# A change to a kernel

A Trainium2 kernel in raw Bass. Each change is traced through the code before it is run; then its result is given, and at the end why.

## The inputs

From the reference program:

~~~python
kernel_name = 'mk_decoder_preln_d1_seqx_r8_d22f24'
~~~

The reference program's inputs, by name, type and shape:

~~~text
x: float32 [16, 128, 256]
ctx_1024: float32 [16, 128, 128]
fside_BxSx2_0: float32 [16, 128, 2]
L0_attn_q_w: float32 [256, 256]
L0_attn_q_b: float32 [256]
L0_attn_k_w: float32 [16, 256]
L0_attn_k_b: float32 [16]
L0_attn_v_w: float32 [16, 256]
L0_attn_v_b: float32 [16]
L0_attn_o_w: float32 [256, 256]
L0_attn_o_b: float32 [256]
L0_xattn_Wq: float32 [256, 256]
L0_xattn_Wkv: float32 [128, 512]
L0_xattn_Wout: float32 [256, 256]
L0_xattn_bout: float32 [256]
L0_ffn_router_w: float32 [16, 256]
L0_ffn_w_gate: float32 [16, 256, 176]
L0_ffn_w_up: float32 [16, 256, 176]
L0_ffn_w_down: float32 [16, 176, 256]
L0_ffn_sh_gate: float32 [256, 704]
L0_ffn_sh_up: float32 [256, 704]
L0_ffn_sh_down: float32 [704, 256]
L0_ffn_sh_gate_w: float32 [256, 1]
~~~

## The kernel

This version passes the check below. Parts that the changes do not touch are left out, as marked.

~~~python
from contextlib import ExitStack
import concourse.bass as bass
from concourse import mybir
F32 = mybir.dt.float32
F32R = mybir.dt.float32r
BF16 = mybir.dt.bfloat16
I32 = mybir.dt.int32
U32 = mybir.dt.uint32
ALU = mybir.AluOpType
ACT = mybir.ActivationFunctionType
AX = mybir.AxisListType
P = 128
NB = 16
D = 256
KC = D // P
UH = 16
HD_A = 16
HD_B = 8
NH_B = 32
CTX = 128
# ... lines 21 to 27 stand in the diff
TT = 512
NT = TOK // TT
FS = NSH * FE
NCH = -(-FS // P)
UNITS = NCH * NT
# ... lines 33 to 35 left out
NBLK = TOPK * TOK // P + NE - 1
# ... lines 37 to 47 left out
def need(eng, sem, value):
    if isinstance(value, int) and value <= 0:
        return
    eng.wait_ge(sem, value)
def by_strip(row):
    return row.rearrange("p (k i y d) -> p y k i d", k=2, i=4, y=2)
def prepare(nc, io, g, tmp):
    early = ExitStack()
    def sb(name, shape, dt=F32):
        return tmp.enter_context(nc.sbuf_tensor(name, shape, dt))
# ... lines 58 to 72 left out
    trig = g["trig"]
    x, s1, mid, acc = g["x"], g["s1"], g["mid"], g["acc"]
# ... lines 75 to 77 left out
    wT_done, wT_out, turned, trig_done = (sem(n) for n in ("wT_done", "wT_out", "turned", "trig_done"))
# ... lines 79 to 84 left out
    def sync(sp):
# ... lines 86 to 88 left out
        for i, name in enumerate(("k_w", "v_w", "router_w")):
            sp.dma_start(kvr_nat[0:UH, i], io[name]).then_inc(kv_in, 16)
# ... lines 91 to 100 left out
    def scalar(act):
        act.wait_ge(cleared, 2)
        act.dma_start(bias_row[:, 0:D], io["q_b"].rearrange("(a n) -> a n", a=1)).then_inc(row_in, 16)
        act.dma_start(bias_row[:, D:D + P].rearrange("a (i z) -> a i z", i=4)[:, :, 0:HD_A],
                      io["k_b"].rearrange("(a r d) -> a r d", a=1, r=1).broadcast_to([1, 4, HD_A])).then_inc(row_in, 16)
# ... lines 106 to 110 left out
    def scalar_trig(act):
        act.wait_ge(turned, 7)
        nc.scalar.activation(trig[:].rearrange("p s b f -> p (s b f)"), ang[:].rearrange("p s b f -> p (s b f)"),
# ... lines 114 to 133 left out
    def vector(dve):
# ... lines 135 to 140 left out
        nc.vector.tensor_copy(vb_heads[:].rearrange("p (h d) -> p h d", d=HD_A),
                              vb_row[:].unsqueeze(1).broadcast_to([1, P // HD_A, HD_A])).then_inc(turned_row, 1)
# ... lines 143 to 149 left out
        small = mid[:, 0:192].rearrange("p (w k n) -> p w k n", w=3, k=KC)
        for k in range(KC):
            nc.vector.tensor_copy(g["wkT"][:, k, :].rearrange("p (i z) -> p i z", i=4)[:, :, 0:HD_A],
                                  small[:, 0, k, 0:HD_A].unsqueeze(1).broadcast_to([P, 4, HD_A])).then_inc(wT_out, 1)
# ... lines 154 to 157 left out
        nc.vector.tensor_copy(vb_wide[:], acc[:, 3:4].broadcast_to([P, P])).then_inc(turned_row, 1)
# ... lines 159 to 164 left out
    def vector_trig(dve):
        dve.wait_ge(pos_in, 16)
        av = ang[:].rearrange("p s b (c f) -> p s b c f", f=2)
        nc.vector.tensor_copy(av[:, 0, :, :, 0], pos[:]).then_inc(turned, 1)
        nc.vector.tensor_scalar(av[:, 0, :, :, 1], pos[:], FREQ1, None, ALU.mult).then_inc(turned, 1)
        dve.wait_ge(turned, 2)
        af = ang[:].rearrange("p s b f -> p s (b f)")
        nc.vector.tensor_scalar(af[:, 1, :], af[:, 0, :], 3.141592653589793 / 2, None, ALU.add).then_inc(turned, 1)
        dve.wait_ge(turned, 3)
        nc.vector.tensor_scalar(turns[:], af, 1 / (2 * 3.141592653589793), ROUND, ALU.mult, ALU.add).then_inc(turned, 1)
        dve.wait_ge(turned, 4)
        nc.vector.tensor_scalar(turns[:], turns[:], ROUND, None, ALU.subtract).then_inc(turned, 1)
        dve.wait_ge(turned, 5)
        a1, t1 = (v.rearrange("p s b f -> p (s b f)") if v is not turns else v for v in (ang[:], turns))
        tf = turns[:].rearrange("p s n -> p (s n)")
        nc.vector.scalar_tensor_tensor(a1, tf, -TWO_PI_HI, a1, ALU.mult, ALU.add).then_inc(turned, 1)
        dve.wait_ge(turned, 6)
        nc.vector.scalar_tensor_tensor(a1, tf, -TWO_PI_LO, a1, ALU.mult, ALU.add).then_inc(consts, 1)
        dve.wait_ge(consts, 3)
        nc.vector.tensor_scalar(a1, a1, PI_IN, -PI_IN, ALU.min, ALU.max).then_inc(turned, 1)
    def vector_later(dve):
# ... lines 186 to 188 left out
        nc.vector.tensor_copy(gather, parts[:, :, :, 0:HD_B + 1]).then_inc(permuted, 1)
        dve.wait_ge(wb_in, 48)
        for part in range(2):
            for k in range(KC):
                nc.vector.tensor_copy(g["wqB"][:, k, part, :].rearrange("p (i f x) -> p i f x", i=4, f=4),
                                      wq_nat[:, k, :].rearrange("p (i x f c) -> p c i f x", i=4, x=8, f=4)[:, part]).then_inc(permuted, 1)
            nc.vector.tensor_copy(g["wkB"][:, part, :].rearrange("p (i f x) -> p i f x", i=4, f=4),
                                  g["wkv"][:, 0:D].rearrange("p (i x f c) -> p c i f x", i=4, x=8, f=4)[:, part]).then_inc(permuted, 1)
    def tensor(pe):
# ... lines 198 to 204 left out
        for w in range(3):
            for k in range(KC):
                n = NE + 1 if w == 2 else UH
                last = nc.tensor.transpose(mid[:, 64 * w + 32 * k:64 * w + 32 * k + n], kvr_nat[0:n, w, P * k:P * k + P], ident[0:n, 0:n])
# ... lines 209 to 229 left out
def self_attention(nc, g, tmp):
    def sb(name, shape, dt=F32):
        return tmp.enter_context(nc.sbuf_tensor(name, shape, dt))
    def sem(name):
        return tmp.enter_context(nc.semaphore(name))
    x, s1, s2, mid, acc = g["x"], g["s1"], g["s2"], g["mid"], g["acc"]
    SL, VS = 4, 8
    trig, wide, rope = g["trig"], g["wide"], g["rope"]
    qa = sb("a_q", [P, SL, 4, P])
    ka = sb("a_k", [P, SL, P])
# ... lines 240 to 245 left out
    mx = sb("a_mx", [P, 2, P])
    mT = sb("a_mT", [UH, 2, P])
# ... lines 248 to 250 left out
    rc = sb("a_rc", [P, UH])
    o = sb("a_o", [P, 2, D])
    oT = sb("a_oT", [P, 2, KC, P])
    stack_in = [sem(f"stack_in{i}") for i in range(SL)]
    mrow_in = [sem(f"mrow_in{i}") for i in range(2)]
    (init, ln_stats, ln_aggr, eps_done, rstd_done, xn_done, trx_done, xnT_done, proj_done, qkv_out, ob_added, s1_done, max_done,
     mT_done, mT_out, s2_done, exp_done, causal_done, pv_done, sums_out, tb_done, rc_done, o_normed, trO_done, oT_done, out_done,
     x_added, widened, tab_done, tab_out) = (sem("a_" + n) for n in (
        "init", "ln_stats", "ln_aggr", "eps_done", "rstd_done", "xn_done", "trx_done", "xnT_done", "proj_done", "qkv_out", "ob_added",
# ... lines 260 to 275 stand in the diff
        return s2[:, i // 2, i % 2, :]
    def sync(sp, c):
        b = c + 1
        if there(b):
            sp.wait_ge(mT_out, b + 1)
            sp.dma_start(qa[HD_A:P:32, b % SL], mT[:, b % 2, :]).then_inc(mrow_in[b % 2], 16)
        b = c + 4
        if there(b):
            sp.wait_ge(qkv_out, b + 1)
            for i in range(4):
                sp.dma_start(qa[32 * i:32 * i + HD_A, b % SL, 2:4, :], qa[32 * i + HD_A:32 * i + 32, b % SL, 0:2, :]).then_inc(stack_in[b % SL], 16)
    def gpsimd(pool, c):
        for u in range(2):
            if there(c):
                pool.wait_ge(exp_done, 2 * c + u + 1)
# ... lines 291 to 294 left out
        if there(b):
            pool.wait_ge(ln_aggr, b + 1)
            nc.gpsimd.tensor_tensor(rstd[:, b % 2, 0:1], mv[:, b % 2, 1:2], g["ln_eps"][:, 0:1], ALU.add).then_inc(eps_done, 1)
            pool.wait_ge(eps_done, b + 1)
            nc.gpsimd.tensor_tensor(rstd[:, b % 2, 1:2], rstd[:, b % 2, 0:1], g["ln_pow"][:, 0:1], ALU.pow).then_inc(rstd_done, 1)
        b = c + 6
        if there(b):
            pool.wait_ge(xn_done, b + 1)
# ... lines 303 to 305 left out
    def vector(dve, c):
        h = c + 2
        if there(h):
            need(dve, mT_done, h - 1)
            dve.wait_ge(s1_done, h + 1)
            nc.vector.tensor_reduce(mx[:, h % 2, 0:8], s2[:, 0].rearrange("p a (n k) -> p (a n) k", n=4), AX.X, ALU.max).then_inc(max_done, 1)
            nc.vector.tensor_reduce(mx[:, h % 2, 8:16], s1[:].rearrange("p a (n k) -> p (a n) k", n=4), AX.X, ALU.max).then_inc(max_done, 1)
        b = c - 2
        if there(b):
            dve.wait_ge(out_done, b + 1)
            dve.wait_ge(ob_added, b + 1)
            nc.vector.tensor_tensor(x[:, b, :], s2[:, 1, 1, D:2 * D], x[:, b, :], ALU.add).then_inc(x_added, 1)
        b = c - 1
        if there(b):
# ... lines 320 to 325 left out
            nc.vector.tensor_tensor(o[:, b % 2, :].rearrange("p (i g d) -> p i g d", i=4, g=4), pv[:, :, :, 0:HD_A],
                                    rcv.unsqueeze(3).broadcast_to([P, 4, 4, HD_A]), ALU.mult).then_inc(o_normed, 1)
        b = c + 7
        if there(b):
            if b in (0, 4):
                dve.wait_ge(g["x_in"][b // 4], (16, 48)[b // 4])
            nc.vector.bn_stats(stats[:, b % 2, :], x[:, b, :]).then_inc(ln_stats, 1)
            dve.wait_ge(ln_stats, b + 1)
            need(dve, rstd_done, b - 1)
            nc.vector.bn_aggr(mv[:, b % 2, :], stats[:, b % 2, :]).then_inc(ln_aggr, 1)
        b = c + 6
        if there(b):
            dve.wait_ge(rstd_done, b + 1)
            need(dve, trx_done, b - 1)
            nc.vector.tensor_scalar(xn[:, b % 2, :], x[:, b, :], mv[:, b % 2, 0:1], rstd[:, b % 2, 1:2],
                                    ALU.subtract, ALU.mult).then_inc(xn_done, 1)
        for n in tables(c + 1):
            need(dve, tab_done, n - 1)
# ... lines 344 to 350 stand in the diff
            if there(c):
                act.wait_ge(s2_done, c + 1)
                need(act, pv_done, c - 1)
                nc.scalar.activation(pt[:, c % 2, u].rearrange("p h q -> p (h q)"), s2[:, u].rearrange("p a n -> p (a n)"),
                                     ACT.Exp, scale=HD_A ** -0.5).then_inc(exp_done, 1)
        exps(c, 0)
        b = c + 1
        if there(b):
# ... lines 359 to 361 left out
            nc.scalar.copy(mT[:, b % 2, :], s1[0:UH, 0, 0:P]).then_inc(mT_out, 1)
        exps(c, 1)
        b = c - 1
        if there(b):
            act.wait_ge(pv_done, b + 1)
            need(act, tb_done, b)
# ... lines 368 to 374 stand in the diff
            nc.scalar.copy(oT[:, b % 2].rearrange("p k t -> p (k t)"), s2[:, 1, 1, 0:D]).then_inc(oT_done, 1)
        b = c + 5
        if there(b):
            act.wait_ge(trx_done, b + 1)
            need(act, proj_done, b - 1)
            nc.scalar.copy(xnT[:, b % 2].rearrange("p k t -> p (k t)"), s2[:, 1, 0, 0:D]).then_inc(xnT_done, 1)
        b = c + 4
        if there(b):
            act.wait_ge(proj_done, b + 1)
            need(act, s2_done, b - SL + 1)
            need(act, pv_done, b - VS + 1)
            if b == 0:
                act.wait_ge(init, 1)
                act.wait_ge(g["ready"]["wT_out"], 9)
            for k in range(KC):
                nc.scalar.activation(qa[:, b % SL, k, :], mid[:, P * k:P * k + P], ACT.Identity, bias=g["qkb"][:, k:k + 1])
            nc.scalar.activation(ka[:, b % SL, :], mid[:, 2 * P:3 * P], ACT.Identity, bias=g["qkb"][:, 2:3])
            nc.scalar.copy(v[:, b % VS, 0:HD_A], mid[:, 3 * P:3 * P + HD_A]).then_inc(qkv_out, 1)
    def tensor(pe, c):
        def shifted(b):
            if not there(b):
                return
            pe.wait_ge(mrow_in[b % 2], 16 * (b // 2 + 1))
            pe.wait_ge(max_done, 2 * upto(b + 1) - 1)
            need(pe, exp_done, 2 * b)
# ... lines 400 to 406 stand in the diff
            last.then_inc(s2_done, 1)
        def turn_max(b):
# ... lines 409 to 420 stand in the diff
                                            pt[:, b % 2, n // 2, 4 * (n % 2) + 2 * half:4 * (n % 2) + 2 * half + 2, :], start=True, stop=True)
            last.then_inc(pv_done, 1)
        def scores(b, c):
            if not there(b):
                return
            pe.wait_ge(stack_in[b % SL], 16 * 4 * (b // SL + 1))
# ... lines 427 to 429 left out
            if there(c):
                pe.wait_ge(exp_done, 2 * c + 1)
            if b == 0:
                pe.wait_ge(g["ready"]["wT_out"], 11)
            need(pe, max_done, 2 * b)
            need(pe, mT_out, b)
            for q in range(4):
                for i in range(4):
                    rows, part = slice(32 * i, 32 * i + 32), slice(32 * q, 32 * q + 32)
                    nc.tensor.matmul(first_bank(i)[part, :], g["identb"][rows, rows],
                                     g["mask_s"][rows, q, :].unsqueeze(1).broadcast_to([32, 4, P]), start=True, stop=False)
            for n in range(4):
                for i in range(4):
                    rows = slice(32 * i, 32 * i + HD_A)
                    last = nc.tensor.matmul(first_bank(i)[:, P * n:P * n + P], qa[rows, b % SL, n, :], ka[rows, b % SL, :], start=False, stop=(n == 3))
            last.then_inc(s1_done, 1)
        shifted(c)
        turn_max(c + 1)
        values(c - 1)
# ... lines 449 to 454 stand in the diff
        scores(c + 2, c)
        b = c - 2
        if there(b):
# ... lines 458 to 463 stand in the diff
        b = c + 5
        if there(b):
            pe.wait_ge(xn_done, b + 1)
            if there(c):
                pe.wait_ge(exp_done, 2 * c + 2)
            need(pe, xnT_done, b)
            for k in range(KC):
                last = nc.tensor.transpose(s2[:, 1, 0, P * k:P * k + P], xn[:, b % 2, P * k:P * k + P], g["ident"][:])
            last.then_inc(trx_done, 1)
# ... lines 473 to 479 left out
        if there(b):
            pe.wait_ge(oT_done, b + 1)
            for k in range(KC):
                last = nc.tensor.matmul(s2[:, 1, 1, D:2 * D], oT[:, b % 2, k, :], g["woT"][:, k, :], start=(k == 0), stop=(k == KC - 1))
            last.then_inc(out_done, 1)
        b = c + 4
        if there(b):
# ... lines 487 to 492 stand in the diff
                for k in range(KC):
                    nc.tensor.matmul(mid[:, P * m:P * m + P], g["wqT"][:, k, P * m:P * m + P], xnT[:, b % 2, k, :],
                                     start=(k == 0), stop=(k == KC - 1))
            for k in range(KC):
                nc.tensor.matmul(mid[:, 2 * P:3 * P], g["wkT"][:, k, :], xnT[:, b % 2, k, :], start=(k == 0), stop=(k == KC - 1))
            for k in range(KC):
                last = nc.tensor.matmul(mid[:, 3 * P:3 * P + HD_A], xnT[:, b % 2, k, :], g["wvT"][:, k, :], start=(k == 0), stop=(k == KC - 1))
            last.then_inc(proj_done, 1)
    return sync, gpsimd, vector, scalar, tensor
def cross_attention(nc, io, g, before, tmp):
    def sb(name, shape, dt=F32):
        return tmp.enter_context(nc.sbuf_tensor(name, shape, dt))
    def sem(name):
        return tmp.enter_context(nc.semaphore(name))
    x, s1, s2, mid, acc = g["x"], g["s1"], g["s2"], g["mid"], g["acc"]
    NH = 2 * NB
    SL = 4
    GW = 8 * (HD_B + 1)
    qk = sb("b_qk", [P, SL, 8, 2, P])
    rot = sb("b_rot", [P, 2, 2, 2, P])
    by_cos = sb("b_by_cos", [P, 2, 2, P])
    by_sin = sb("b_by_sin", [P, 2, 2, P])
# ... lines 515 to 521 left out
    mx = sb("b_mx", [P, 2, P])
    mT = sb("b_mT", [NH_B, 2, P])
    pt = sb("b_pt", [P, 2, 2, 8, P])
    sums = sb("b_sums", [P, 512])
    rc = sb("b_rc", [P, NH_B])
    o = sb("b_o", [P, 2, D])
    oT = sb("b_oT", [P, 2, KC, P])
# ... lines 529 to 545 stand in the diff
        return (c + 1) // 2 if c % 2 and -1 <= c < NH - 1 else None
    def first_bank(i):
        return s2[:, 0, i, :] if i < 2 else s1[:, i - 2, :]
    def second_bank(i):
        return s2[:, i // 2, i % 2, :]
    def sync(sp, c):
        b = batch(c + 8)
        if b is not None:
            need(sp, trx_done, b - 1)
            sp.dma_start(ctx[:, b % 2, :], io["ctx"][b]).then_inc(ctx_in[b % 2], 16)
        b = turned(c)
        if b is not None:
            sp.wait_ge(mT_out, b + 1)
            sp.dma_start(qk[HD_B:P:32, b % SL, :, 0, :], mT[:, b % 2, :]).then_inc(mrow_in[b % 2], 16)
# ... lines 560 to 565 stand in the diff
                    sp.dma_start(qk[32 * i + 4 * part:32 * i + 4 * part + 4, b % SL], rot[32 * i:32 * i + 32, b % 2, part]).then_inc(qk_in[b % SL], 16)
    def gpsimd(pool, c):
        b = batch(c + 8)
        if b is not None:
            pool.wait_ge(ln_aggr, b + 1)
            nc.gpsimd.tensor_tensor(rstd[:, b % 2, 0:1], mv[:, b % 2, 1:2], g["ln_eps"][:, 0:1], ALU.add).then_inc(eps_done, 1)
            pool.wait_ge(eps_done, b + 1)
            nc.gpsimd.tensor_tensor(rstd[:, b % 2, 1:2], rstd[:, b % 2, 0:1], g["ln_pow"][:, 0:1], ALU.pow).then_inc(rstd_done, 1)
        b = batch(c + 5)
        if b is not None:
            pool.wait_ge(cos_done, b + 1)
            pool.wait_ge(sin_done, b + 1)
            if b >= 2:
                pool.wait_ge(qk_in[(b - 2) % SL], STACK * ((b - 2) // SL + 1))
            nc.gpsimd.tensor_tensor(rot[:, b % 2, 0], by_cos[:, 0], by_sin[:, 1], ALU.subtract).then_inc(rot_done, 1)
            nc.gpsimd.tensor_tensor(rot[:, b % 2, 1], by_cos[:, 1], by_sin[:, 0], ALU.add).then_inc(rot_done, 1)
        b = batch(c + 7)
        if b is not None:
            pool.wait_ge(xn_done, b + 1)
            nc.gpsimd.tensor_tensor(x[:, b, :], x[:, b, :], g["ob"][:, 1, :], ALU.add).then_inc(ob_added, 1)
    def vector(dve, c):
        b = batch(c - 4)
        if b is not None:
            dve.wait_ge(out_done, b + 1)
            dve.wait_ge(ob_added, b + 1)
            nc.vector.tensor_tensor(x[:, b, :], mid[:, 0:D], x[:, b, :], ALU.add).then_inc(x_added, 1)
        b = batch(c + 8)
        if b is not None:
            dve.wait_ge(before["x_added"], b + 1)
            nc.vector.bn_stats(stats[:, b % 2, :], x[:, b, :]).then_inc(ln_stats, 1)
            dve.wait_ge(ln_stats, b + 1)
            need(dve, rstd_done, b - 1)
            nc.vector.bn_aggr(mv[:, b % 2, :], stats[:, b % 2, :]).then_inc(ln_aggr, 1)
        b = batch(c + 5)
# ... lines 600 to 605 stand in the diff
        b = batch(c + 7)
        if b is not None:
            dve.wait_ge(rstd_done, b + 1)
            need(dve, trx_done, b - 1)
            nc.vector.tensor_scalar(xn[:, b % 2, :], x[:, b, :], mv[:, b % 2, 0:1], rstd[:, b % 2, 1:2],
                                    ALU.subtract, ALU.mult).then_inc(xn_done, 1)
        h = c + 3
        if half(h):
            need(dve, mT_done, h // 2 - 1)
            dve.wait_ge(s1_done, h + 1)
            rows = mx[:, (h // 2) % 2, 0:NH_B].rearrange("p (i u n) -> p u i n", i=4, u=2)[:, h % 2]
            nc.vector.tensor_reduce(rows[:, 0:2], s2[:, 0].rearrange("p a (n k) -> p a n k", n=4), AX.X, ALU.max).then_inc(max_done, 1)
            nc.vector.tensor_reduce(rows[:, 2:4], s1[:].rearrange("p a (n k) -> p a n k", n=4), AX.X, ALU.max).then_inc(max_done, 1)
        b = batch(c - 2)
        if b is not None:
            dve.wait_ge(tb_done, b + 1)
            need(dve, trO_done, b - 1)
            pv = acc[:].rearrange("p (i n) -> p i n", i=4)[:, :, 0:GW].rearrange("p i (h w) -> p i h w", w=HD_B + 1)
            rcv = rc[:].rearrange("p (i h) -> p i h", i=4)
            nc.vector.reciprocal(rcv, pv[:, :, :, HD_B]).then_inc(rc_done, 1)
            dve.wait_ge(rc_done, b + 1)
            nc.vector.tensor_tensor(o[:, b % 2, :].rearrange("p (i h d) -> p i h d", i=4, h=8), pv[:, :, :, 0:HD_B],
                                    rcv.unsqueeze(3).broadcast_to([P, 4, 8, HD_B]), ALU.mult).then_inc(o_normed, 1)
    def scalar(act, c):
        def exps(c, u):
            if half(c):
                act.wait_ge(s2_done, c + 1)
                need(act, pv_done, c - 1)
                nc.scalar.activation(pt[:, c % 2, u].rearrange("p h q -> p (h q)"), s2[:, u].rearrange("p a n -> p (a n)"),
                                     ACT.Exp, scale=HD_B ** -0.5).then_inc(exp_done, 1)
        exps(c, 0)
        b = turned(c)
        if b is not None:
# ... lines 639 to 641 left out
            nc.scalar.copy(mT[:, b % 2, :], s1[0:NH_B, 0, 0:P]).then_inc(mT_out, 1)
        exps(c, 1)
        b = batch(c - 2)
        if b is not None:
            act.wait_ge(pv_done, 2 * b + 2)
            need(act, tb_done, b)
            nc.scalar.copy(sums[:], acc[:]).then_inc(sums_out, 1)
        b = batch(c + 2)
# ... lines 650 to 656 stand in the diff
                                      s2[:, 1, 0, 0:D].rearrange("p (i u n d) -> p u i n d", i=4, u=2, n=4)[:, u])
            last.then_inc(v_out, 1)
        b = batch(c - 3)
        if b is not None:
            act.wait_ge(trO_done, b + 1)
            nc.scalar.copy(oT[:, b % 2].rearrange("p k t -> p (k t)"), s2[:, 1, 1, 0:D]).then_inc(oT_done, 1)
        b = batch(c + 7)
        if b is not None:
            act.wait_ge(trx_done, b + 1)
            nc.scalar.copy(xcT[:, b % 4].rearrange("p k t -> p (k t)"), s2[:, 1, 0, 0:3 * P]).then_inc(xcT_done, 1)
    def tensor(pe, c):
# ... lines 668 to 675 stand in the diff
            need(pe, v_out, min((h + 1) // 2, NB - 1) + 1)
            need(pe, xcT_done, min((h + 6) // 2, NB - 1) + 1)
            need(pe, oT_done, (h - 4) // 2 + 1)
            for n in range(4):
                for i in range(4):
                    rows = slice(32 * i, 32 * i + HD_B + 1)
# ... lines 682 to 700 stand in the diff
                for n in range(4):
                    last = nc.tensor.matmul(acc[VW * n:VW * n + VW, P * i:P * i + P], v[:, b % 2, i, u, n, :], pt[:, u, i // 2, 4 * (i % 2) + n, :],
                                            start=(u == 0 and i == 0), stop=(u == 1 and i == 3))
            last.then_inc(pv_done, 1)
        def scores(h, c):
            if not half(h):
                return
# ... lines 708 to 717 stand in the diff
                pe.wait_ge(exp_done, 2 * c + 1)
            for n in range(4):
                for i in range(4):
                    pair = qk[32 * i:32 * i + HD_B, b % SL, 4 * u + n]
# ... lines 722 to 728 stand in the diff
        if b is not None:
# ... lines 730 to 735 stand in the diff
            pe.wait_ge(sums_out, b + 1)
            for i in range(4):
                last = nc.tensor.matmul(acc[:, P * i:P * i + GW], sums[:, P * i:P * i + P], g["gather"][:], start=True, stop=True)
            last.then_inc(tb_done, 1)
        b = batch(c + 6)
# ... lines 741 to 748 stand in the diff
                for k in range(KC):
                    nc.tensor.matmul(mid[:, 2 * P * part:2 * P * part + P], g["wqB"][:, k, part, :], xcT[:, b % 4, k, :], start=(k == 0), stop=(k == KC - 1))
                last = nc.tensor.matmul(mid[:, 2 * P * part + P:2 * P * part + 2 * P], g["wkB"][:, part, :], xcT[:, b % 4, KC, :], start=True, stop=True)
            last.then_inc(proj_done, 1)
        b = batch(c - 3)
        if b is not None:
# ... lines 755 to 760 stand in the diff
        b = batch(c + 7)
        if b is not None:
            pe.wait_ge(xn_done, b + 1)
# ... lines 764 to 772 stand in the diff
            nc.tensor.transpose(s2[:, 1, 0, 2 * P:3 * P], ctx[:, b % 2, :], g["ident"][:]).then_inc(trx_done, 1)
        b = batch(c - 3)
# ... lines 775 to 780 stand in the diff
    return sync, gpsimd, vector, scalar, tensor
def attention(nc, io, g, tmp):
    ready = prepare(nc, io, g, tmp)
    own = self_attention(nc, g, tmp)
# ... lines 785 to 803 stand in the diff
        @block.gpsimd
        def _(pool):
            ready["gpsimd"](pool)
# ... lines 807 to 819 stand in the diff
            nc.vector.memset(b["mx"][:], 0.0)
            ready["vector"](dve)
            for t in range(first, last + 1):
                step(dve, 2, t)
                if t == -5:
# ... lines 825 to 830 left out
        def _(act):
            ready["scalar"](act)
            for t in range(first, last + 1):
# ... lines 834 to 837 left out
        def _(pe):
            ready["tensor"](pe)
            for t in range(first, last + 1):
# ... lines 841 to 843 left out
def mixture(nc, io, g, out, tmp):
    def sb(name, shape, dt=F32):
        return tmp.enter_context(nc.sbuf_tensor(name, shape, dt))
    def sem(name):
        return tmp.enter_context(nc.semaphore(name))
    x, ident, s1, s2, last2 = g["x"], g["ident"], g["s1"], g["s2"], g["last2"]
    BT = TT // P
# ... lines 851 to 902 left out
    table = sb("table", [P, 2 * NBLK])
# ... lines 904 to 928 left out
    (ln_stats, ln_aggr, eps_done, rstd_done, xn_done, trx_done, x_full, x_hi, x_lo, lgT_done, lgT_out, logit_done) = (sem("m_" + n) for n in (
        "ln_stats", "ln_aggr", "eps_done", "rstd_done", "xn_done", "trx_done", "x_full", "x_hi", "x_lo", "lgT_done", "lgT_out", "logit_done"))
# ... lines 931 to 946 left out
    def gate_up(part, q, n):
        return sgu[:, :, part, 2 * P * q:2 * P * q + 2 * n].rearrange("p k (w n) -> p w k n", w=2)
    def rows_of(u):
        return FS - P * (NCH - 1) if u % NCH == NCH - 1 else P
    with nc.Block() as block:
        @block.sync
        def _(sp):
# ... lines 954 to 958 left out
            def experts(first, n):
                for w, name in enumerate(("w_gate", "w_up")):
                    for k in range(KC):
                        col = 2 * FE * k + FE * w
                        sp.dma_start(wx[:, first:first + n, col:col + FE], io[name][first:first + n, P * k:P * k + P, :].rearrange("e p i -> p e i")).then_inc(w_in, 16)
                sp.dma_start(wx[0:FD, first:first + n, 4 * FE:4 * FE + D], io["w_down"][first:first + n, 0:FD, :].rearrange("e p n -> p e n")).then_inc(w_in, 16)
                sp.dma_start(wx[0:FD, first:first + n, 4 * FE + D:WXW], io["w_down"][first:first + n, FD:FE, :].rearrange("e p n -> p e n")).then_inc(w_in, 16)
            for n in range(NR):
                sp.wait_ge(xn_done, n + 1)
# ... lines 968 to 988 left out
        def _(pool):
# ... lines 990 to 1000 left out
            for n in range(NR):
                four = slice(BT * n, BT * n + BT)
                pool.wait_ge(ln_aggr, BT * n + BT)
                nc.gpsimd.tensor_tensor(rstd[:, 0, four], mv[:, four, 1], g["ln_eps"][:, 0:1].broadcast_to([P, BT]), ALU.add).then_inc(eps_done, 1)
                pool.wait_ge(eps_done, n + 1)
                nc.gpsimd.tensor_tensor(rstd[:, 1, four], rstd[:, 0, four], g["ln_pow"][:, 0:1].broadcast_to([P, BT]), ALU.pow).then_inc(rstd_done, 1)
# ... lines 1007 to 1014 left out
            def product(u):
# ... lines 1016 to 1018 left out
                nc.gpsimd.tensor_tensor(h[0:r, u % 2, :], h[0:r, u % 2, :], sg[0:r, u % 2, :], ALU.mult).then_inc(h_done, 1)
# ... lines 1020 to 1040 left out
        def _(act):
            def split_hi(q):
# ... lines 1043 to 1045 left out
                nc.scalar.copy(gate_up(0, q, n), raw_gu[:, :, :, P * q:P * q + n]).then_inc(w_hi, 1)
            for n in range(NR):
# ... lines 1048 to 1050 left out
                for a in range(2):
                    act.wait_ge(trx_done, 2 * n + a + 1)
                    src = s1[:, a, :].rearrange("p (i k t) -> p i k t", i=2, k=KC)
                    nc.scalar.copy(xf[:, :, 2 * P * a:2 * P * a + 2 * P].rearrange("p k (i t) -> p i k t", i=2), src).then_inc(x_full, 1)
                    nc.scalar.copy(xhi[n][:, :, 2 * P * a:2 * P * a + 2 * P].rearrange("p k (i t) -> p i k t", i=2), src).then_inc(x_hi, 1)
# ... lines 1056 to 1060 left out
                nc.scalar.copy(lgT, s2[0:NE + 1, 0, 0, :]).then_inc(lgT_out, 1)
            def unit_out(u):
# ... lines 1063 to 1068 left out
                src = s1[r:2 * r, u % 2, :] if packed(u) else s2[0:r, u % 2, 0, :]
                nc.scalar.copy(h[0:r, u % 2, :], src).then_inc(up_out, 1)
# ... lines 1071 to 1077 left out
            for i in range(NBLK + 3):
                if i < NBLK:
                    act.wait_ge(xt_done, i + 1)
                    need(act, gu_done, i - 1)
                    nc.scalar.copy(xT[:, i % 2, :], s1[:, i % 2, 0:D]).then_inc(xt_out, 1)
# ... lines 1083 to 1088 left out
                if 0 <= n:
# ... lines 1090 to 1092 left out
                    nc.scalar.copy(ys[:, n % RING, :], last2[:, n % 2, 0:D]).then_inc(y_out, 1)
# ... lines 1094 to 1096 left out
        def _(dve):
            nc.vector.memset(pr[:, :, NE:NE + 4], -1.0).then_inc(r_dve, 1)
            def moments(n):
                for b in range(BT * n, BT * n + BT):
                    nc.vector.bn_stats(stats[:, b, :], x[:, b, :]).then_inc(ln_stats, 1)
                dve.wait_ge(ln_stats, BT * n + BT)
                for b in range(BT * n, BT * n + BT):
                    nc.vector.bn_aggr(mv[:, b, :], stats[:, b, :]).then_inc(ln_aggr, 1)
            def normalised(n):
                dve.wait_ge(rstd_done, n + 1)
                need(dve, trx_done, 2 * (n - 1))
                if n >= 2:
                    dve.wait_ge(xn_stored[n % 2], 16)
                for i in range(BT):
                    b = BT * n + i
                    last = nc.vector.tensor_scalar(xn[:, n % 2, i, :], x[:, b, :], mv[:, b, 0:1], rstd[:, 1, b:b + 1], ALU.subtract, ALU.mult)
                last.then_inc(xn_done, 1)
# ... lines 1114 to 1138 left out
            wide = lambda a: a.unsqueeze(2).broadcast_to([P, NB, NE])
            flat = lambda a: a.rearrange("p b e -> p (b e)")
            dve.wait_ge(logit_done, NR)
            nc.vector.tensor_reduce(red[:, 0, :], lps, AX.X, ALU.max).then_inc(ln_stats, 1)
            dve.wait_ge(ln_stats, NB + 1)
# ... lines 1144 to 1147 left out
            then(nc.vector.tensor_tensor(pr[:, :, 0:NE], pr[:, :, 0:NE], wide(red[:, 1, :]), ALU.mult))
# ... lines 1149 to 1158 left out
            then(nc.vector.tensor_tensor_scan(flat(nth[:]), flat(resets[:]), flat(chosen[:, 0:NB, :]), 0.0, ALU.mult, ALU.add))
            then(nc.vector.tensor_tensor(nth[:], nth[:], chosen[:, 0:NB, :], ALU.mult))
# ... lines 1161 to 1164 left out
            then(nc.vector.tensor_tensor_scan(ends[:], resets[:, 0, :], padded[:], 0.0, ALU.mult, ALU.add))
            then(nc.vector.tensor_tensor(starts[:], ends[:], padded[:], ALU.subtract))
            then(nc.vector.tensor_tensor(slot[:], ranks[:, 0:NB * NE].rearrange("p (b e) -> p b e", b=NB),
                                         starts[:].unsqueeze(1).broadcast_to([P, NB, NE]), ALU.add))
            for j in range(TOPK):
                then(nc.vector.scalar_tensor_tensor(pick[:], nth[:], float(j + 1), slot[:], ALU.is_equal, ALU.mult))
# ... lines 1171 to 1179 left out
            def shared_out(t):
                dve.wait_ge(down_done, NCH * (t + 1))
                for i in range(BT):
                    b = BT * t + i
                    last = nc.vector.scalar_tensor_tensor(x[:, b, :], s2[:, i // 2, 1, D * (i % 2):D * (i % 2) + D], red[:, 3, b:b + 1], x[:, b, :],
                                                          ALU.mult, ALU.add)
# ... lines 1186 to 1189 left out
            for grp in range(TOPK * NB // HC):
# ... lines 1191 to 1193 left out
                nc.vector.tensor_tensor(rows_hot, iota_b[:].unsqueeze(1).broadcast_to([P, HC, P]),
                                        row_of[:, here].unsqueeze(2).broadcast_to([P, HC, P]), ALU.is_equal)
# ... lines 1196 to 1198 left out
                nc.vector.tensor_scalar(blocks_hot[:, :, 1, :], blocks_hot[:, :, 1, :], lane[:, 0:1], None, ALU.mult).then_inc(hot_done, 1)
# ... lines 1200 to 1212 left out
            for i in range(1, NBLK + 2):
                n = i - 1
                if n < NBLK:
                    dve.wait_ge(silu_e, n + 1)
                    need(dve, ht_done, n - 1)
                    nc.vector.tensor_tensor(hb[:, n % 2, 0:FE], s2[:, n % 2, 0, FE:2 * FE], sb_gate[:, n % 2, :], ALU.mult).then_inc(h_e, 1)
# ... lines 1219 to 1245 left out
        def _(pe):
            def transposes(n):
                pe.wait_ge(xn_done, n + 1)
                need(pe, x_hi, 2 * n)
                for a in range(2):
# ... lines 1251 to 1253 left out
                    last.then_inc(trx_done, 1)
# ... lines 1255 to 1268 left out
            def hidden(u):
# ... lines 1270 to 1285 left out
                for w, ps, done in ((0, s1[0:r, u % 2, :], gate_done), (1, s2[0:r, u % 2, 0, :], up_done)):
# ... lines 1287 to 1293 left out
                    last.then_inc(done, 1)
# ... lines 1295 to 1377 left out
def build(nc, io, out):
    with ExitStack() as ctx:
        def sb(name, shape, dt=F32):
            return ctx.enter_context(nc.sbuf_tensor(name, shape, dt))
        g = {
# ... lines 1383 to 1386 left out
            "s1": ctx.enter_context(nc.psum_tensor("s1", [P, 2, 512], F32)),
            "s2": ctx.enter_context(nc.psum_tensor("s2", [P, 2, 2, 512], F32)),
# ... lines 1389 to 1432 left out
~~~

## The check

Each version is built for the chip and then run in the instruction-level simulator with its race detector on. The run must end, and the outputs must be finite and agree with the reference within bounds. A version can fail by a data race, a semaphore race, a deadlock, NaN or inf, wrong values, a read of memory that it has not written, or a refusal by the build. The simulator fills memory that was never written with NaN and refuses most reads of bytes that still belong to an earlier tile.

## Change 1, to the kernel above

~~~diff
--- before.py
+++ after.py
@@ -21,7 +21,7 @@
 EPS = 1e-5
 MASKED = -1e30
 VW = 32
-BEHIND = 19
+LAG = 6
 NE, TOPK, FE = 16, 4, 176
 NSH = 4
 TOK = NB * P
@@ -260,16 +260,19 @@
         "s1_done", "max_done", "mT_done", "mT_out", "s2_done", "exp_done", "causal_done", "pv_done", "sums_out", "tb_done", "rc_done",
         "o_normed", "trO_done", "oT_done", "out_done", "x_added", "widened", "tab_done", "tab_out"))
     FIRST, LAST = -7, NB + 1
-    g["self"] = {"init": init, "mx": mx, "v": v, "exp_done": exp_done, "x_added": x_added, "xnT_done": xnT_done, "qkv_out": qkv_out,
-                 "max_done": max_done, "mT_out": mT_out, "o_normed": o_normed, "steps": (FIRST, LAST)}
     def there(b):
         return 0 <= b < NB
     def upto(b):
-        return min(b, NB - 1) + 1
-    def crossed(t):
-        return (t - 1 - BEHIND + 7) // 2 + 1
+        return max(min(b, NB - 1) + 1, 0)
+    g["self"] = {"init": init, "mx": mx, "v": v, "exp_done": exp_done, "x_added": x_added, "xnT_done": xnT_done, "qkv_out": qkv_out,
+                 "max_done": max_done, "mT_out": mT_out, "o_normed": o_normed, "oT_done": oT_done, "tab_out": tab_out,
+                 "upto": upto, "steps": (FIRST, LAST)}
+    def crossed(c):
+        return 2 * (c - 1 - LAG)
     def tables(c):
         return (c - 1,) if 1 <= c <= 8 else ()
+    def table(n):
+        return 1 - n % 2, n // 2
     def first_bank(i):
         return s2[:, 0, i, :] if i < 2 else s1[:, i - 2, :]
     def second_bank(i):
@@ -344,7 +347,8 @@
             if n == 0:
                 dve.wait_ge(g["ready"]["trig_done"], 1)
             for strip in range(4):
-                src = trig[:, n // 4, 4 * (n % 4):4 * (n % 4) + 4, :].unsqueeze(3).broadcast_to([P, 4, 4, 8])
+                part, four = table(n)
+                src = trig[:, part, 4 * four:4 * four + 4, :].unsqueeze(3).broadcast_to([P, 4, 4, 8])
                 nc.vector.tensor_copy(wide[:, n % 2, :, 32 * strip:32 * strip + 32].rearrange("p b (f x) -> p b f x", x=8), src).then_inc(widened, 1)
     def scalar(act, c):
         def exps(c, u):
@@ -368,7 +372,8 @@
             nc.scalar.copy(sums[:], acc[:]).then_inc(sums_out, 1)
         for n in tables(c):
             act.wait_ge(tab_done, n + 1)
-            nc.scalar.copy(rope[:, n // 4, 4 * (n % 4):4 * (n % 4) + 4, :].rearrange("p b t -> p (b t)"), mid).then_inc(tab_out, 1)
+            part, four = table(n)
+            nc.scalar.copy(rope[:, part, 4 * four:4 * four + 4, :].rearrange("p b t -> p (b t)"), mid).then_inc(tab_out, 1)
         b = c - 2
         if there(b):
             act.wait_ge(trO_done, b + 1)
@@ -400,7 +405,12 @@
             pe.wait_ge(xnT_done, upto(b + 4))
             need(pe, oT_done, b - 2)
             need(pe, x_added, b - 2)
-            need(pe, g["cross"]["xcT_done"], crossed(b))
+            cross = g["cross"]
+            need(pe, cross["max_done"], 2 * cross["halves"](crossed(b) + 3) - 1)
+            need(pe, cross["exp_done"], 2 * cross["halves"](crossed(b)))
+            need(pe, cross["v_out"], cross["upto"](crossed(b) + 2))
+            need(pe, cross["xcT_done"], cross["upto"](crossed(b) + 6))
+            need(pe, cross["oT_done"], cross["upto"](crossed(b) - 4))
             for i in range(4):
                 rows = slice(32 * i, 32 * i + HD_A + 1)
                 last = nc.tensor.matmul(second_bank(i), ka[rows, b % SL, :], qa[rows, b % SL], start=True, stop=True)
@@ -409,12 +419,14 @@
             if not there(b):
                 return
             pe.wait_ge(max_done, 2 * b + 2)
+            need(pe, g["cross"]["max_done"], 2 * g["cross"]["halves"](crossed(b - 1) + 3))
             nc.tensor.matmul(s1[:, 0, 0:P], mx[:, b % 2, :], g["nident"][:], start=True, stop=True).then_inc(mT_done, 1)
         def values(b):
             if not there(b):
                 return
             pe.wait_ge(causal_done, 2 * b + 2)
             need(pe, o_normed, b)
+            need(pe, g["cross"]["o_normed"], g["cross"]["upto"](crossed(b + 1) - 2))
             for half in range(2):
                 for n in range(4):
                     last = nc.tensor.matmul(acc[VW * n:VW * n + VW, 2 * P * half:2 * P * half + 2 * P], v[:, b % VS, :],
@@ -449,6 +461,7 @@
         for n in tables(c):
             pe.wait_ge(widened, 4 * n + 4)
             pe.wait_ge(qkv_out, upto(c + 3))
+            need(pe, g["cross"]["sin_done"], g["cross"]["upto"](crossed(c) + 6))
             for q in range(4):
                 last = nc.tensor.transpose(mid[:, P * q:P * q + P], wide[:, n % 2, q, :], g["ident"][:])
             last.then_inc(tab_done, 1)
@@ -458,6 +471,8 @@
             pe.wait_ge(o_normed, b + 1)
             if there(c):
                 pe.wait_ge(exp_done, 2 * c + 2)
+            need(pe, g["cross"]["exp_done"], 2 * g["cross"]["halves"](crossed(c)))
+            need(pe, g["cross"]["oT_done"], g["cross"]["upto"](crossed(c) - 4))
             for k in range(KC):
                 last = nc.tensor.transpose(s2[:, 1, 1, P * k:P * k + P], o[:, b % 2, P * k:P * k + P], g["ident"][:])
             last.then_inc(trO_done, 1)
@@ -487,6 +502,8 @@
             pe.wait_ge(xnT_done, b + 1)
             need(pe, qkv_out, b)
             need(pe, tab_out, min(c, 8))
+            need(pe, g["cross"]["sin_done"], g["cross"]["upto"](crossed(c) + 6))
+            need(pe, g["cross"]["x_added"], g["cross"]["upto"](crossed(c) - 4))
             if b == 0:
                 pe.wait_ge(g["ready"]["wT_out"], 9)
             for m in range(2):
@@ -529,17 +546,25 @@
     qk_in = [sem(f"qk_in{i}") for i in range(SL)]
     mrow_in = [sem(f"b_mrow_in{i}") for i in range(2)]
     ctx_in = [sem(f"ctx_in{i}") for i in range(2)]
-    (zeroed, init, ln_stats, ln_aggr, eps_done, rstd_done, xn_done, trx_done, xcT_done, proj_done, cos_done, sin_done, rot_done,
+    (zeroed, init, v_init, ln_stats, ln_aggr, eps_done, rstd_done, xn_done, trx_done, xcT_done, proj_done, cos_done, sin_done, rot_done,
      ob_added, vp_done, v_out, s1_done, max_done, mT_done, mT_out, s2_done, exp_done, pv_done, sums_out, tb_done, rc_done,
      o_normed, trO_done, oT_done, out_done, x_added) = (sem("b_s_" + n) for n in (
-        "zeroed", "init", "ln_stats", "ln_aggr", "eps_done", "rstd_done", "xn_done", "trx_done", "xcT_done", "proj_done", "cos_done",
+        "zeroed", "init", "v_init", "ln_stats", "ln_aggr", "eps_done", "rstd_done", "xn_done", "trx_done", "xcT_done", "proj_done", "cos_done",
         "sin_done", "rot_done", "ob_added", "vp_done", "v_out", "s1_done", "max_done", "mT_done", "mT_out", "s2_done", "exp_done",
         "pv_done", "sums_out", "tb_done", "rc_done", "o_normed", "trO_done", "oT_done", "out_done", "x_added"))
     FIRST, LAST = -8, NH + 2
     STACK = 16 * 8
-    g["cross"] = {"init": init, "zeroed": zeroed, "mx": mx, "qk": qk, "v": v, "xcT_done": xcT_done, "steps": (FIRST, LAST)}
     def half(h):
         return 0 <= h < NH
+    def halves(h):
+        return max(min(h, NH - 1) + 1, 0)
+    def upto(n):
+        return max(min(n // 2, NB - 1) + 1, 0)
+    def beside(c):
+        return (c + 1) // 2 + LAG
+    g["cross"] = {"init": init, "zeroed": zeroed, "v_init": v_init, "mx": mx, "qk": qk, "v": v, "max_done": max_done, "exp_done": exp_done,
+                  "v_out": v_out, "xcT_done": xcT_done, "oT_done": oT_done, "o_normed": o_normed, "sin_done": sin_done, "x_added": x_added,
+                  "halves": halves, "upto": upto, "steps": (FIRST, LAST)}
     def batch(n):
         return n // 2 if n % 2 == 0 and 0 <= n < NH else None
     def turned(c):
@@ -560,6 +585,8 @@
         b = batch(c + 5)
         if b is not None:
             need(sp, s2_done, 2 * (b - SL) + 2)
+            if b < SL:
+                sp.wait_ge(init, b + 1)
             for part in range(2):
                 sp.wait_ge(rot_done, 2 * b + part + 1)
                 for i in range(4):
@@ -600,6 +627,7 @@
         if b is not None:
             dve.wait_ge(proj_done, b + 1)
             need(dve, rot_done, 2 * b)
+            dve.wait_ge(before["tab_out"], 2 * (b // 4) + 2)
             for table, dst, done in ((1, by_cos, cos_done), (0, by_sin, sin_done)):
                 nc.vector.tensor_tensor(dst[:].rearrange("p a w t -> p (a w) t"), mid[:].rearrange("p (a t) -> p a t", a=4),
                                         g["rope"][:, table, b, :].unsqueeze(1).broadcast_to([P, 4, P]), ALU.mult).then_inc(done, 1)
@@ -650,7 +678,7 @@
         if b is not None:
             act.wait_ge(vp_done, b + 1)
             if b == 0:
-                act.wait_ge(init, 6)
+                act.wait_ge(v_init, 2)
             need(act, pv_done, 2 * b - 2)
             for u in range(2):
                 last = nc.scalar.copy(v[:, b % 2, :, u, :, UH * u:UH * u + HD_B],
@@ -668,8 +696,12 @@
         def shifted(h):
             if not half(h):
                 return
-            if h == 0:
-                pe.wait_ge(before["x_added"], NB)
+            own = beside(h)
+            need(pe, before["max_done"], 2 * before["upto"](own + 2) - 1)
+            need(pe, before["exp_done"], 2 * before["upto"](own))
+            need(pe, before["xnT_done"], before["upto"](own + 5))
+            need(pe, before["oT_done"], before["upto"](own - 2))
+            need(pe, before["x_added"], before["upto"](own - 2))
             pe.wait_ge(mrow_in[(h // 2) % 2], 16 * (h // 4 + 1))
             pe.wait_ge(max_done, 2 * min(h + 2, NH - 1) + 1)
             need(pe, exp_done, 2 * h)
@@ -682,19 +714,20 @@
                     pair = qk[rows, (h // 2) % SL, 4 * (h % 2) + n]
                     last = nc.tensor.matmul(second_bank(i)[:, P * n:P * n + P], pair[:, 1, :], pair[:, 0, :], start=(n == 0), stop=(n == 3))
             last.then_inc(s2_done, 1)
-        def turn_max(b):
+        def turn_max(b, c):
             if b is None:
                 return
             pe.wait_ge(max_done, 4 * b + 4)
+            need(pe, before["max_done"], 2 * before["upto"](beside(c) + 2))
+            need(pe, before["mT_out"], before["upto"](beside(c) + 1))
             nc.tensor.matmul(s1[:, 0, 0:P], mx[:, b % 2, :], g["nident"][:], start=True, stop=True).then_inc(mT_done, 1)
         def values(h):
             if not half(h):
                 return
             b, u = h // 2, h % 2
-            if h == 0:
-                pe.wait_ge(before["o_normed"], NB)
             pe.wait_ge(exp_done, 2 * h + 2)
             if u == 0:
+                need(pe, before["o_normed"], before["upto"](beside(h + 1) - 1))
                 need(pe, o_normed, b)
                 pe.wait_ge(v_out, b + 1)
             for i in range(4):
@@ -708,10 +741,9 @@
             b, u = h // 2, h % 2
             if u == 0:
                 pe.wait_ge(qk_in[b % SL], STACK * (b // SL + 1))
-            if h == 0:
-                pe.wait_ge(before["exp_done"], 2 * NB)
-                pe.wait_ge(before["max_done"], 2 * NB)
-                pe.wait_ge(before["mT_out"], NB)
+            need(pe, before["exp_done"], 2 * before["upto"](beside(c)))
+            need(pe, before["max_done"], 2 * before["upto"](beside(c) + 2))
+            need(pe, before["mT_out"], before["upto"](beside(c) + 1))
             need(pe, max_done, 2 * h)
             need(pe, mT_out, h // 2)
             if half(c):
@@ -722,7 +754,7 @@
                     last = nc.tensor.matmul(first_bank(i)[:, P * n:P * n + P], pair[:, 0, :], pair[:, 1, :], start=(n == 0), stop=(n == 3))
             last.then_inc(s1_done, 1)
         shifted(c)
-        turn_max(turned(c))
+        turn_max(turned(c), c)
         values(c - 1)
         scores(c + 3, c)
         b = batch(c + 2)
@@ -730,6 +762,8 @@
             if half(c):
                 pe.wait_ge(exp_done, 2 * c + 2)
             pe.wait_ge(xcT_done, min((c + 6) // 2, NB - 1) + 1)
+            need(pe, before["exp_done"], 2 * before["upto"](beside(c)))
+            need(pe, before["xnT_done"], before["upto"](beside(c) + 5))
             nc.tensor.matmul(s2[:, 1, 0, 0:D], xcT[:, b % 4, KC, :], g["wkv"][:, D:2 * D], start=True, stop=True).then_inc(vp_done, 1)
         b = batch(c - 2)
         if b is not None:
@@ -741,8 +775,9 @@
         if b is not None:
             pe.wait_ge(xcT_done, b + 1)
             need(pe, x_added, (c - 4) // 2 + 1)
+            need(pe, before["qkv_out"], before["upto"](beside(c) + 4))
+            need(pe, before["tab_out"], min(beside(c), 8))
             if b == 0:
-                pe.wait_ge(before["qkv_out"], NB)
                 pe.wait_ge(g["ready"]["permuted"], 7)
                 pe.wait_ge(g["ready"]["wb_in"], 48)
             for part in range(2):
@@ -755,6 +790,8 @@
             pe.wait_ge(o_normed, b + 1)
             if half(c):
                 pe.wait_ge(exp_done, 2 * c + 2)
+            need(pe, before["oT_done"], before["upto"](beside(c) - 2))
+            need(pe, before["x_added"], before["upto"](beside(c) - 2))
             for k in range(KC):
                 last = nc.tensor.transpose(s2[:, 1, 1, P * k:P * k + P], o[:, b % 2, P * k:P * k + P], g["ident"][:])
             last.then_inc(trO_done, 1)
@@ -764,9 +801,8 @@
             pe.wait_ge(ctx_in[b % 2], 16 * (b // 2 + 1))
             if half(c):
                 pe.wait_ge(exp_done, 2 * c + 2)
-            if c < 0:
-                pe.wait_ge(before["exp_done"], 2 * min(c + BEHIND + 1, NB))
-                pe.wait_ge(before["xnT_done"], NB)
+            need(pe, before["exp_done"], 2 * before["upto"](beside(c)))
+            need(pe, before["xnT_done"], before["upto"](beside(c) + 5))
             need(pe, v_out, min((c + 1) // 2, NB - 1) + 1)
             for k in range(KC):
                 nc.tensor.transpose(s2[:, 1, 0, P * k:P * k + P], xn[:, b % 2, P * k:P * k + P], g["ident"][:])
@@ -775,6 +811,7 @@
         if b is not None:
             pe.wait_ge(oT_done, b + 1)
             pe.wait_ge(sin_done, min((c + 5) // 2, NB - 1) + 1)
+            need(pe, before["qkv_out"], before["upto"](beside(c) + 4))
             for k in range(KC):
                 last = nc.tensor.matmul(mid[:, 0:D], oT[:, b % 2, k, :], g["wout"][:, k, :], start=(k == 0), stop=(k == KC - 1))
             last.then_inc(out_done, 1)
@@ -785,19 +822,18 @@
     a = g["self"]
     other = cross_attention(nc, io, g, a, tmp)
     b = g["cross"]
-    first, last = a["steps"][0], b["steps"][1] + BEHIND
+    first, last = a["steps"][0], b["steps"][1] // 2 + LAG
     def step(eng, n, t):
         if t <= a["steps"][1]:
             own[n](eng, t)
-        if t - BEHIND >= b["steps"][0]:
-            other[n](eng, t - BEHIND)
+        for c in (2 * (t - LAG) - 1, 2 * (t - LAG)):
+            if b["steps"][0] <= c <= b["steps"][1]:
+                other[n](eng, c)
     with nc.Block() as block:
         @block.sync
         def _(sp):
             ready["sync"](sp)
             for t in range(first, last + 1):
-                if t - BEHIND == b["steps"][0]:
-                    sp.wait_ge(b["init"], 6)
                 step(sp, 0, t)
             for spent in g["spent"]:
                 sp.sem_clear(spent)
@@ -807,13 +843,13 @@
             nc.gpsimd.memset(a["v"][:], 1.0).then_inc(a["init"], 1)
             for t in range(first, last + 1):
                 step(pool, 1, t)
-                if 1 <= t <= 4:
-                    nc.gpsimd.memset(b["qk"][:, t - 1], 1.0).then_inc(b["init"], 1)
-                if t == 5:
+                if t == 4:
                     nc.gpsimd.memset(b["v"][:], 0.0).then_inc(b["zeroed"], 1)
                     pool.wait_ge(b["zeroed"], 1)
                     for u in range(2):
-                        nc.gpsimd.memset(b["v"][:, :, :, u, :, UH * u + HD_B:UH * u + HD_B + 1], 1.0).then_inc(b["init"], 1)
+                        nc.gpsimd.memset(b["v"][:, :, :, u, :, UH * u + HD_B:UH * u + HD_B + 1], 1.0).then_inc(b["v_init"], 1)
+                if 0 <= t <= 3:
+                    nc.gpsimd.memset(b["qk"][:, t], 1.0).then_inc(b["init"], 1)
         @block.vector
         def _(dve):
             nc.vector.memset(a["mx"][:], 0.0)
~~~

### Trace

1. The diff in order.
- `BEHIND = 19` becomes `LAG = 6`.
- `g["self"]` gains `oT_done`, `tab_out` and `upto`; `upto` is clamped at 0; `crossed(c)` becomes `2 * (c - 1 - LAG)`; `table(n)` is new.
- The vector and scalar table loops use `part, four = table(n)` on `trig` and `rope`.
- Self `shifted`, `turn_max`, `values`, `tables`, the o transpose and the projection gain waits on cross semaphores (banks of `s1`, `s2`, `acc`, `mid`).
- Cross gains `v_init`, `halves`, `upto`, `beside` and a larger `g["cross"]`.
- Cross sync waits `init` at `b + 1` for `b < SL`; vector waits `tab_out`; scalar waits `v_init`.
- Cross PE replaces its whole-stage waits by waits indexed with `beside(c)`.
- `step` runs one self step, then cross steps `2(t-6)-1` and `2(t-6)`. The `qk` memsets move to t = 0..3, the `v` memsets to t = 4, and the sync wait for `init` 6 goes.

2. Index helpers. For c = 2(t-6), `(c + 1) // 2 + 6` gives t; for c = 2(t-6)-1 it gives t also. So `beside(c)` is the self step that shares the round. `crossed(t)` = 2(t-7), the last cross step of round t-1. Both match `step`. The first cross step, -8, falls at t = 2, and the last, NH + 2 = 34, at t = 23 = 34 // 2 + 6, so no step is dropped.

3. Does cross layer norm find its row in time? Batch b is taken at c = 2b-8, which is t = b+2. Self vector adds row b at its step b+2, earlier on the same queue, and the code waits `before["x_added"]` at b+1. That closes.

4. Is `rope` filled under the index that is read? n = 0 gives part 1, four 0; n = 1 gives part 0, four 0. Copy and widening use the same pair. Batches 0..3 wait `tab_out` >= 2, batch 4 waits 4, and batch 15 waits 8, all reached by t = 8. The rotation reads `g["rope"][:, table, b, :]` with the same layout, so the new order is consistent.

5. Do the initial values precede their use? `qk[:, t]` is set at t = 0..3 and raises `init` to t+1. The stacking DMA of batch b waits `init` at b+1, up to 4, in slot b. For `v`, the zeroing is waited through `zeroed`, then two memsets raise `v_init` to 2; scalar waits 2 at batch 0, c = -2, t = 5. Both are ordered.

6. Now the new waits on `mid`. Cross projection of batch b is at c = 2b-6, and its reader on vector, `batch(c + 5)`, is at c = 2b-5. Batch 0 is projected at c = -6, which is t = 3, and rotated at c = -5, which is t = 4. The reader therefore lies one round after the writer.

7. The self table turn on PE holds `need(pe, g["cross"]["sin_done"], g["cross"]["upto"](crossed(c) + 6))`. By hand:
- c = 1: crossed -12, upto(-6) = max(-3+1, 0) = 0, no wait.
- c = 2: upto(-4) = 0. c = 3: crossed -8, upto(-2) = -1+1 = 0.
- c = 4: crossed -6, upto(0) = 1, so PE waits `sin_done` >= 1.
- c = 8: upto(8) = 5.
`tables(4)` is `(3,)`, so the wait at c = 4 is really issued.

8. Who raises `sin_done` to 1? Only the cross vector rotation of batch 0, at c = -5. `step(dve, 2, 4)` runs `own[2](dve, 4)` in full before `other[2](dve, -5)`. Can vector get through its self step 4 while PE is held in the tables?
The self vector function opens with h = c + 2 = 6: `dve.wait_ge(s1_done, h + 1)`, which is `s1_done` >= 7. That semaphore is raised once per `scores` call, by `last.then_inc(s1_done, 1)`. The seventh increment is that of `scores(6, 4)`.

9. Where is `scores(6, 4)` on PE? The tensor function issues `shifted(c)`, `turn_max(c + 1)`, `values(c - 1)`, then `for n in tables(c):` with the new wait, and only after it `scores(c + 2, c)`. PE is one instruction stream, and a wait on it holds what follows. The circle is:
- PE at step 4 in `tables(4)` waits `sin_done` >= 1.
- Vector at step 4 waits `s1_done` >= 7 before reaching the rotation at c = -5.
- `s1_done` 7 comes from PE after the wait.
Could another increment open it? Earlier `scores` calls give b = 0..5, six increments, and `sin_done` has no producer besides the rotation. Nothing opens the circle.

10. Is the same wait harmless at the self projection? It also asks for `sin_done` of round t, but stands after `scores`, the sum turn and the output product. The vector's self waits of that step, `s1_done`, `tb_done` and `out_done`, are served by then, so there it can be met. Only the placement before `scores` closes a circle.

11. Remaining waits, briefly. Cross `shifted(h)` waits on `before` `max_done`, `exp_done`, `xnT_done`, `oT_done` and `x_added` for self round `beside(h)`, whose work is issued earlier in each queue. Self `turn_max` waits `halves(crossed(b-1)+3)`, with b = c+1, the half reduced in round c-1. Self `values` waits cross `o_normed` up to crossed-2, which is also round c-1. These name completed rounds. In rounds before t = 4 the only cross PE work is the transposes of batch 0 and 1 and the projection of batch 0. Those are guarded by `exp_done`, `xnT_done`, `qkv_out` and `tab_out`, and no earlier unordered access to a bank shows.

12. Weighing. The circle between PE and vector at round t = 4 depends on program order in two queues and on counts 1 and 7, so it is met on every schedule and before any output. No race is seen ahead of it. The forecast is that the kernel stops in a deadlock, with PE on `b_s_sin_done` and vector on `a_s1_done`.

Verdict before the run: it deadlocks (chance of passing: 3 in 100).

### Result

The version deadlocked.

~~~text
DeadlockException: Deadlock detected!
simulate(): machine quiescent with 20 timeline(s) still parked — deadlock:
  core 0 I-1047: parked on SemWait { wait: SyncWait { sync_type: semaphore, id: 137, ant_name: Some("a_s1_done"), wait_mode: sem_ge_imm, wait_value: Some(7), wait_reg: None }, receive_overhead_ns: 7 }
  core 0 I-137: parked on SemWait { wait: SyncWait { sync_type: semaphore, id: 135, ant_name: Some("a_qkv_out"), wait_mode: sem_ge_imm, wait_value: Some(9), wait_reg: None }, receive_overhead_ns: 0 }
  core 0 I-1842: parked on SemWait { wait: SyncWait { sync_type: semaphore, id: 154, ant_name: Some("a_tab_done"), wait_mode: sem_ge_imm, wait_value: Some(4), wait_reg: None }, receive_overhead_ns: 8 }
  core 0 I-3025: parked on SemWait { wait: SyncWait { sync_type: semaphore, id: 176, ant_name: Some("b_s_sin_done"), wait_mode: sem_ge_imm, wait_value: Some(1), wait_reg: None }, receive_overhead_ns: 29 }
[cut]
~~~

## Trying a fix

Step 9 found this circle: the vector parks on a_s1_done 7, PE on b_s_sin_done 1. ACT parks on a_tab_done 4, ahead of the oT copy that feeds out_done, so both table blocks must move. A lower sin_done count would let the turn overwrite unread mid.

~~~diff
--- before.py
+++ after.py
@@ -371,17 +371,17 @@
             need(act, tb_done, b)
             nc.scalar.copy(sums[:], acc[:]).then_inc(sums_out, 1)
+        b = c - 2
+        if there(b):
+            act.wait_ge(trO_done, b + 1)
+            nc.scalar.copy(oT[:, b % 2].rearrange("p k t -> p (k t)"), s2[:, 1, 1, 0:D]).then_inc(oT_done, 1)
+        b = c + 5
+        if there(b):
+            act.wait_ge(trx_done, b + 1)
+            need(act, proj_done, b - 1)
+            nc.scalar.copy(xnT[:, b % 2].rearrange("p k t -> p (k t)"), s2[:, 1, 0, 0:D]).then_inc(xnT_done, 1)
         for n in tables(c):
             act.wait_ge(tab_done, n + 1)
             part, four = table(n)
             nc.scalar.copy(rope[:, part, 4 * four:4 * four + 4, :].rearrange("p b t -> p (b t)"), mid).then_inc(tab_out, 1)
-        b = c - 2
-        if there(b):
-            act.wait_ge(trO_done, b + 1)
-            nc.scalar.copy(oT[:, b % 2].rearrange("p k t -> p (k t)"), s2[:, 1, 1, 0:D]).then_inc(oT_done, 1)
-        b = c + 5
-        if there(b):
-            act.wait_ge(trx_done, b + 1)
-            need(act, proj_done, b - 1)
-            nc.scalar.copy(xnT[:, b % 2].rearrange("p k t -> p (k t)"), s2[:, 1, 0, 0:D]).then_inc(xnT_done, 1)
         b = c + 4
         if there(b):
@@ -459,11 +459,4 @@
         turn_max(c + 1)
         values(c - 1)
-        for n in tables(c):
-            pe.wait_ge(widened, 4 * n + 4)
-            pe.wait_ge(qkv_out, upto(c + 3))
-            need(pe, g["cross"]["sin_done"], g["cross"]["upto"](crossed(c) + 6))
-            for q in range(4):
-                last = nc.tensor.transpose(mid[:, P * q:P * q + P], wide[:, n % 2, q, :], g["ident"][:])
-            last.then_inc(tab_done, 1)
         scores(c + 2, c)
         b = c - 2
@@ -498,4 +491,11 @@
                 last = nc.tensor.matmul(s2[:, 1, 1, D:2 * D], oT[:, b % 2, k, :], g["woT"][:, k, :], start=(k == 0), stop=(k == KC - 1))
             last.then_inc(out_done, 1)
+        for n in tables(c):
+            pe.wait_ge(widened, 4 * n + 4)
+            pe.wait_ge(qkv_out, upto(c + 3))
+            need(pe, g["cross"]["sin_done"], g["cross"]["upto"](crossed(c) + 6))
+            for q in range(4):
+                last = nc.tensor.transpose(mid[:, P * q:P * q + P], wide[:, n % 2, q, :], g["ident"][:])
+            last.then_inc(tab_done, 1)
         b = c + 4
         if there(b):
~~~

PE now issues scores, the sums turn and the output product before waiting for sin_done, so the vector can finish its self step and rotate. ACT copies oT and xnT before it waits for tab_done, and still copies the table before the projection reuses mid. All counts stay; tab_out still reaches 2 at t = 2, 4 at t = 4. The remaining risk is a race or wrong bank guard later in the interleaving, hidden by the early stop. Chance of passing: 77 in 100.

The patched version passed the check.

The run confirms that the wait for `sin_done` can be met behind the output product; it tested all hunks together, and the patched version was not run on a chip. The patch cures the fault with every count kept, giving up only the table turn's earlier place. "both table blocks must move" holds only while the rotation keeps its place behind the vector's self step of round 4. "the sums turn" rests on left-out lines.

## Why change 1 failed

The rule: a wait added to an in-order queue is safe only if its producer can be reached without work that the same queue issues after the wait. It comes from the code's program order; the Trainium skill's overview gives each engine its own instruction stream, synchronised only by semaphores. Before the change, the first cross projection waited for `before["qkv_out"]` to reach `NB`. By then all table turns had used `mid`, so they needed no wait on the cross rotation. A chip would hang on the failing version as well (not run).

The trace in hindsight. The forecast was right, with the true cause. Steps 7 to 9 decided it.

Step 11 is false twice. "the transposes of batch 0 and 1" before t = 4: `batch(c + 7)` gives batch 0 at c = -7, round 3, but batch 1 at c = -5, round 4. "These name completed rounds": the `beside(c)` waits name the self step of the same round t.

Step 10 is too narrow in "Only the placement before `scores` closes a circle". Vector's self step 4 also waits for `out_done` of batch 2 before the rotation, so a table wait after `scores` but before the output product would close one too. Its other claim, that the projection's `sin_done` wait can be met, is borne out by the pass of the patched version.

The trace named no second fault, and that pass shows none behind the deadlock.

To carry over. When two pipelines are interleaved in the same queues and a wait on the other's semaphore is added, compute the round of its producer. If it is the same round or a later one, check whether the producer's queue first needs something that the waiting queue issues later, directly or through a third queue.
